# A change to a kernel

A Trainium2 kernel in Tile for eight cores. Each change is traced through the code before it is run; then its result is given, and at the end why.

## The inputs

From the reference program:

~~~python
kernel_name = 'mk_conv_preact_d2_conv_nchw512_6dc32e'
_drawn_inputs = setup_float32
def setup_float32(seed: int = 0):
    np.random.seed(seed)
    _w = jnp.asarray
    def _rec_inputs():
        import jax
        import jax.numpy as jnp
        _gk = jax.random.key(0)
        x = -9.26e-05 + 0.9999 * jax.random.normal(jax.random.fold_in(_gk, 1), (32, 512, 48, 48), jnp.float32)
        return x
    x = _rec_inputs()
    def _L0_conv_setup():
        import jax, jax.numpy as jnp
        import numpy as np
        K = 3
        M = 4
        key = jax.random.key(0)
        ks = jax.random.split(key, 10)
        N, C, H, W = (32, 512, 48, 48)
        Cm = C // M
        P = 512
        sc = 0.05
        x = jax.random.normal(ks[0], (N, C, H, W), jnp.float32)
        Wc = jax.random.normal(ks[1], (Cm, C), jnp.float32) * sc
        bc = jax.random.normal(ks[2], (Cm,), jnp.float32) * sc
        Wkk = jax.random.normal(ks[3], (K * K,), jnp.float32) * sc
        bkk = jax.random.normal(ks[4], (K * K,), jnp.float32) * sc
        Wck = jax.random.normal(ks[5], (Cm, 2), jnp.float32) * sc
        bck = jax.random.normal(ks[6], (Cm,), jnp.float32) * sc
        b_ad = jax.random.normal(ks[7], (Cm,), jnp.float32) * sc
        Wf = jax.random.normal(ks[8], (P, Cm), jnp.float32) * sc
        bf = jax.random.normal(ks[9], (P,), jnp.float32) * sc
        return {'x': x, 'Wc': Wc, 'bc': bc, 'Wkk': Wkk, 'bkk': bkk, 'Wck': Wck, 'bck': bck, 'b_ad': b_ad, 'Wf': Wf, 'bf': bf}
    _L0_conv_all = _L0_conv_setup()
    _L0_conv_in = {k: v for k, v in _L0_conv_all.items() if k in ('Wc', 'bc', 'Wkk', 'bkk', 'Wck', 'bck', 'b_ad', 'Wf', 'bf', )}
    del _L0_conv_all
    def _L1_conv_setup():
        import jax, jax.numpy as jnp
        import numpy as np
        key = jax.random.key(0)
        k1, k2 = jax.random.split(key)
        B, Cin, Cout, K, H, W = (32, 16, 16, 3, 256, 256)
        x = jax.random.normal(k1, (1, B * Cin, H, W), dtype=jnp.float32)
        kernels = jax.random.normal(k2, (B * Cout, Cin, K, K), dtype=jnp.float32)
        return {'x': x, 'kernels': kernels, 'batch_size': B}
    _L1_conv_all = _L1_conv_setup()
    _L1_conv_in = {k: v for k, v in _L1_conv_all.items() if k in ('kernels', )}
    del _L1_conv_all
    return {
        "x": x,
        "L0_conv_Wc": _L0_conv_in["Wc"],
        "L0_conv_bc": _L0_conv_in["bc"],
        "L0_conv_Wkk": _L0_conv_in["Wkk"],
        "L0_conv_bkk": _L0_conv_in["bkk"],
        "L0_conv_Wck": _L0_conv_in["Wck"],
        "L0_conv_bck": _L0_conv_in["bck"],
        "L0_conv_b_ad": _L0_conv_in["b_ad"],
        "L0_conv_Wf": _L0_conv_in["Wf"],
        "L0_conv_bf": _L0_conv_in["bf"],
        "L1_conv_kernels": _L1_conv_in["kernels"],
    }
def setup_float32(seed=0):
    import zlib
    import numpy as np
    out = dict(_drawn_inputs(seed))
    spreads = {}
    factors = {'L0_conv_bc': 8.0,
     'L0_conv_Wkk': 64.0,
     'L0_conv_bkk': 27.782,
     'L0_conv_b_ad': 44.279,
     'L0_conv_bf': 24.515}
    for name, (base, spread) in spreads.items():
        noise = np.random.default_rng([zlib.crc32(name.encode()), seed]).standard_normal(out[name].shape)
        drawn = base * np.exp(spread * noise) if base else spread * noise
        out[name] = jnp.asarray(drawn.astype(out[name].dtype))
    for name, factor in factors.items():
        out[name] = (out[name] * factor).astype(out[name].dtype)
    return out
def setup_inputs():
    return {k: jnp.asarray(v).astype(jnp.bfloat16) for k, v in setup_float32(0).items()}
~~~

## The kernel

This version passes the check below.

~~~python
import concourse.bass as bass
import concourse.tile as tile
from concourse import mybir
from concourse.libnrt import (
    PhysicalAddress,
    get_dma_mask_from_physical,
    logical_to_physical_core_id,
)
BF = mybir.dt.bfloat16
F32 = mybir.dt.float32
ALU = mybir.AluOpType
ACT = mybir.ActivationFunctionType
AX = mybir.AxisListType
ENG = mybir.EngineType
NS = 4
NB = 4
HW = 2304
CH = [(0, 10), (10, 10), (20, 10), (30, 10), (40, 8)]
TAPS = [(-1, -1), (-1, 0), (-1, 1), (0, -1), (0, 1), (1, -1), (1, 0), (1, 1), (0, 0)]
def input_shard_spec():
    return {"x": (("core_a", "core_b", "hbm"), None, None, None)}
def _select(nc, t, pattern, conds, base_val):
    nc.gpsimd.memset(t, base_val)
    for base, mult, steps in conds:
        nc.gpsimd.affine_select(t, t, [[s, n] for s, n in zip(steps, pattern)], ALU.is_ge, 0.0, base=base,
                                channel_multiplier=mult)
def kernel(tc, ins, outs):
    nc = tc.nc
    out = outs[0]
    x = ins["x"]
    from contextlib import ExitStack
    with ExitStack() as es:
        wp = es.enter_context(tc.sbuf_pool(name="wts", bufs=1))
        xp = es.enter_context(tc.sbuf_pool(name="xp", bufs=1))
        sp = es.enter_context(tc.sbuf_pool(name="work", bufs=1))
        st = es.enter_context(tc.sbuf_pool(name="stat", bufs=2))
        rp = es.enter_context(tc.sbuf_pool(name="recv", bufs=1))
        su = es.enter_context(tc.sbuf_pool(name="setup", bufs=1))
        psA = es.enter_context(tc.psum_pool(name="psA", bufs=2))
        psL = es.enter_context(tc.psum_pool(name="psL", bufs=4))
        psS = es.enter_context(tc.psum_pool(name="psS", bufs=2))
        slots = [[rp.tile([128, HW], BF, name=f"slot{c}_{i}") for i in range(2)] for c in range(1, 8)]
        _compute(tc, nc, ins, x, wp, xp, sp, st, su, psA, psL, psS, out, slots)
def _compute(tc, nc, ins, x, wp, xp, sp, st, su, psA, psL, psS, out, slots, exchange=True):
        X = [[xp.tile([128, HW], BF, name=f"X{s}_{b}") for b in range(NB)] for s in range(NS)]
        def load(s):
            for b in range(NB):
                nc.sync.dma_start(X[s][b][:], x[s, b * 128:(b + 1) * 128].rearrange("c h w -> c (h w)"))
        load(0)
        wc_sb = su.tile([128, 512], BF, name="wc_sb")
        nc.sync.dma_start(wc_sb[:], ins["L0_conv_Wc"][:, :])
        k_sb = su.tile([128, 4, 144], BF, name="k_sb")
        nc.sync.dma_start(k_sb[:], ins["L1_conv_kernels"].rearrange("(b p) i k l -> p b (i k l)", p=128))
        wf_sb = su.tile([128, 4, 128], BF, name="wf_sb")
        nc.sync.dma_start(wf_sb[:], ins["L0_conv_Wf"].rearrange("(b p) c -> p b c", p=128))
        vr = wp.tile([6, 128], BF, name="vr")
        nc.sync.dma_start(vr[0:1, :], ins["L0_conv_bc"][:].unsqueeze(0))
        nc.sync.dma_start(vr[1:2, :], ins["L0_conv_b_ad"][:].unsqueeze(0))
        nc.sync.dma_start(vr[2:6, :], ins["L0_conv_bf"].rearrange("(b p) -> b p", p=128))
        for s in range(1, NS):
            load(s)
        ones_f = wp.tile([128, 1], F32, name="ones_f")
        nc.vector.memset(ones_f[:], 1.0)
        warm = wp.tile([128, 1], F32, name="warm")
        nc.scalar.activation(warm[:], ones_f[:], ACT.Abs_reciprocal_sqrt)
        eps = wp.tile([128, 1], F32, name="eps")
        nc.vector.memset(eps[:], 1e-5)
        identb = wp.tile([128, 128], BF, name="identb")
        _select(nc, identb[:], [128], [(0, 1, [-1]), (0, -1, [1])], 1.0)
        lr = su.tile([1, 2, 9], BF, name="lr")
        nc.gpsimd.dma_start(lr[:, 0, :], ins["L0_conv_Wkk"][:].unsqueeze(0))
        nc.gpsimd.dma_start(lr[:, 1, :], ins["L0_conv_bkk"][:].unsqueeze(0))
        wr = su.tile([1, 384], BF, name="wr")
        nc.gpsimd.dma_start(wr[:, 0:256], ins["L0_conv_Wck"].rearrange("o j -> (o j)").unsqueeze(0))
        nc.gpsimd.dma_start(wr[:, 256:384], ins["L0_conv_bck"][:].unsqueeze(0))
        G16 = wp.tile([128, 8, 16], F32, name="G16")
        _select(nc, G16[:], [8, 16], [(0, 1, [-16, 0]), (15, -1, [16, 0])], 1.0 / 16.0)
        Gn = wp.tile([128, 128], F32, name="Gn")
        nc.gpsimd.tensor_scalar(Gn[:], G16[:].rearrange("p a b -> p (a b)"), 1.0 / 2304.0, None, op0=ALU.mult)
        bd = wp.tile([128, 4, 16], BF, name="bd")
        bd2 = su.tile([128, 4, 16], BF, name="bd2")
        nc.gpsimd.tensor_scalar(bd2[:], G16[:, 4:8, :], 16.0, None, op0=ALU.mult)
        nc.gpsimd.tensor_scalar(bd[:], G16[:, 0:4, :], 16.0, None, op0=ALU.mult)
        nc.gpsimd.tensor_tensor(bd[:], bd[:], bd2[:], ALU.add)
        s64 = wp.tile([128, 64], BF, name="s64")
        nc.gpsimd.tensor_tensor(s64[:], identb[:, 0:64], identb[:, 64:128], ALU.add)
        hm = wp.tile([128, 2], F32, name="hm")
        _select(nc, hm[:], [2], [(0, 1, [-64]), (63, -1, [64])], 1.0)
        ones_r = wp.tile([1, 16], BF, name="ones_r")
        nc.vector.memset(ones_r[:], 1.0)
        L = su.tile([1, 3, 9, 12], BF, name="L")
        nc.gpsimd.memset(L[:], 0.0)
        nc.gpsimd.memset(L[:, 1].rearrange("p t k -> p (t k)")[:, 1:108:13], 1.0)
        nc.gpsimd.memset(L[:, 2, :, 10:12], 1.0)
        nc.gpsimd.tensor_copy(L[:, 0, :, 0:1], lr[:, 0, :].unsqueeze(2))
        nc.gpsimd.tensor_copy(L[:, 0, :, 10:12], lr[:, 1, :].unsqueeze(2).broadcast_to([1, 9, 2]))
        W3 = su.tile([1, 3, 128], BF, name="W3")
        nc.gpsimd.tensor_copy(W3[:, 0:2, :], wr[:, 0:256].rearrange("p (o j) -> p j o", j=2))
        nc.gpsimd.tensor_copy(W3[:, 2, :], wr[:, 256:384])
        lom = wp.tile([12, 1], F32, name="lom")
        _select(nc, lom[:], [1], [(-11, 1, [0])], -1.0)
        fpad = [wp.tile([128, 50, 50], BF, name=f"fpad{i}") for i in range(2)]
        for f in fpad:
            nc.gpsimd.memset(f[:, 0:50:49, :], 0.0)
            nc.gpsimd.memset(f[:, 1:49, 0:50:49], 0.0)
        gsT = [wp.tile([12, 128], BF, name=f"gsT{i}") for i in range(2)]
        for g in gsT:
            nc.vector.memset(g[:], 1.0)
        vf = wp.tile([128, 6], F32, name="vf")
        bc, bad, bf = vf[:, 0:1], vf[:, 1:2], vf[:, 2:6]
        WcT = wp.tile([128, 4, 128], BF, name="WcT")
        WfT = wp.tile([128, 4, 128], BF, name="WfT")
        R = wp.tile([12, 9, 128], BF, name="R")
        L1W = wp.tile([128, 4, 9, 64], BF, name="L1W")
        KS = wp.tile([128, 4, 64], F32, name="KS")
        KS2 = wp.tile([128, 4, 2, 64], BF, name="KS2")
        def setup_w(which):
            if which == 0:
                pv = psS.tile([128, 6], BF, name="pv", tag="S")
                nc.tensor.transpose(pv[:], vr[:], identb[0:6, 0:6])
                nc.vector.tensor_copy(vf[:], pv[:])
            src, dst = ((wc_sb[:].rearrange("p (b c) -> p b c", b=4), WcT), (wf_sb[:], WfT))[which]
            pt = psA.tile([128, 4, 128], BF, name="pt", tag="A")
            for b in range(NB):
                nc.tensor.transpose(pt[:, b, :], src[:, b, :], identb[:])
            nc.scalar.copy(dst[:], pt[:])
        prs = []
        def setup_r_mm():
            Rh = st.tile([12, 9, 128], BF, name="Rh", tag="dW", bufs=1)
            for t in range(3):
                pr = psL.tile([12, 3, 128], F32, name="pr", tag="L")
                for u in range(3):
                    for j in range(3):
                        nc.tensor.matmul(pr[:, u, :], L[:, j, 3 * t + u, :], W3[:, j, :], start=j == 0, stop=j == 2)
                prs.append((pr, Rh))
        def setup_r_ev():
            for t in range(3):
                pr, Rh = prs[t]
                nc.scalar.copy(Rh[:, 3 * t:3 * t + 3, :], pr[:])
                nc.vector.scalar_tensor_tensor(R[:, 3 * t:3 * t + 3, :], Rh[:, 3 * t:3 * t + 3, :], lom[:], pr[:],
                                               ALU.mult, ALU.add)
        KE = sp.tile([128, 4, 9, 4, 16], BF, name="KE", tag="y")
        for b in range(NB):
            kv = k_sb[:, b, :].rearrange("p (i t) -> p t i", t=9)
            nc.gpsimd.tensor_copy(KE[:, b], kv.unsqueeze(2).broadcast_to([128, 9, 4, 16]))
        bdv = bd[:].rearrange("p g i -> p (g i)")
        order = [(dy + 1) * 3 + dx + 1 for (dy, dx) in TAPS]
        pas = {}
        def setup_l1_mm(b):
            pa = psL.tile([128, 8, 64], F32, name="pa", tag="L")
            pc = psS.tile([128, 64], F32, name="pc", tag="S")
            kv = KE[:, b].rearrange("p t g i -> p t (g i)")
            for t in range(9):
                for a in range(2):
                    dst = pc[64 * a:64 * a + 64, :] if t == 8 else pa[64 * a:64 * a + 64, t, :]
                    nc.tensor.matmul(dst, kv[:, order[t], :], identb[:, 64 * a:64 * a + 64], start=True, stop=True,
                                     tile_position=(0, 64 * a))
            pas[b] = (pa, pc)
        def setup_l1_ev(b):
            pa, pc = pas[b]
            nc.vector.tensor_tensor(L1W[:, b, 8, :], pc[:], bdv, ALU.mult)
            nc.vector.tensor_tensor(L1W[:, b, 0:8, :], pa[:], bdv.unsqueeze(1).broadcast_to([128, 8, 64]), ALU.mult)
            ks = KS[:, b, :]
            nc.gpsimd.tensor_tensor(ks, L1W[:, b, 0, :], L1W[:, b, 1, :], ALU.add)
            for t in range(2, 9):
                nc.gpsimd.tensor_tensor(ks, ks, L1W[:, b, t, :], ALU.add)
            for a in range(2):
                nc.gpsimd.tensor_scalar(KS2[:, b, a, :], ks, hm[:, a:a + 1], None, op0=ALU.mult)
        G16f = G16[:].rearrange("p a b -> p (a b)")
        class S:
            pass
        def stats0():
            c = S()
            c.sv = st.tile([128, 4, 12], F32, name="sv")
            nc.vector.memset(c.sv[:, :, 2:3], 0.0)
            pms = []
            prev = []
            for b in range(NB):
                xt = X[0][b]
                jk = sp.tile([128, HW], BF, name="jk0", tag="xpad", bufs=4)
                nc.scalar.activation(jk[:], xt[:], ACT.Square, scale=1.0 / 48.0, accum_out=c.sv[:, b, 1:2])
                pm = psL.tile([128, 128], F32, name="pm", tag="L")
                for q in range(18):
                    nc.tensor.matmul(pm[:], identb[:], xt[:, q * 128:(q + 1) * 128], start=q == 0, stop=q == 17)
                pms.append(pm[:])
                ops = [op for _, op in maxops(c, xt, b)]
                ops[0]()
                if prev:
                    prev.pop(0)()
                ops[1]()
                if prev:
                    prev.pop(0)()
                    mean(c, pms[b - 1], b - 1)
                    prev.pop(0)()
                prev = ops[2:]
            prev.pop(0)()
            mean(c, pms[3], 3)
            prev.pop(0)()
            prev.pop(0)()
            return c
        def mean_mm(c, s, b):
            if b == 0:
                c.pm = psS.tile([128, 4, 128], F32, name="pm4", tag="S")
            for q in range(18):
                nc.tensor.matmul(c.pm[:, b, :], identb[:], X[s][b][:, q * 128:(q + 1) * 128], start=q == 0,
                                 stop=q == 17)
        def mean(c, pm, b):
            jk2 = sp.tile([128, 128], BF, name="jk2", tag="jk2")
            nc.vector.tensor_scalar(jk2[:], pm, 1.0 / 2304.0, 0.0, op0=ALU.mult, op1=ALU.add,
                                    accum_out=c.sv[:, b, 0:1])
        def maxops(c, xt, b):
            src = xt[:].rearrange("p (a r w) -> p a (r w)", a=3, r=16)
            mx = sp.tile([128, 3, 384], BF, name="mx", bufs=2)
            def first():
                nc.vector.tensor_tensor(mx[:], src[:, :, 0:384], src[:, :, 384:768], ALU.max)
            def half(n):
                return lambda: nc.vector.tensor_tensor(mx[:, :, 0:n], mx[:, :, 0:n], mx[:, :, n:2 * n], ALU.max)
            def last():
                nc.vector.tensor_reduce(c.sv[:, b, 3:12], mx[:, :, 0:48].rearrange("p a (c w) -> p a c w", c=3),
                                        axis=AX.X, op=ALU.max)
            return [(0.67, first), (0.4, half(192)), (0.3, half(96)), (0.2, half(48)), (0.25, last)]
        def stats_tasks(s):
            c = S()
            c.sv = st.tile([128, 4, 12], F32, name="sv")
            dve, act = [], []
            for b in range(NB):
                xt = X[s][b]
                for k in range(2):
                    def square(xt=xt, b=b, k=k):
                        jk = sp.tile([128, 1152], BF, name="jk", tag="jk")
                        nc.scalar.activation(jk[:], xt[:, k * 1152:(k + 1) * 1152], ACT.Square, scale=1.0 / 48.0,
                                             accum_out=c.sv[:, b, 1 + k:2 + k])
                    act.append((1.1, square))
                box = []
                def start(xt=xt, b=b, box=box):
                    box.extend(op for _, op in maxops(c, xt, b))
                    box[0]()
                dve.append((0.67, start))
                for i, us in ((1, 0.4), (2, 0.3), (3, 0.2), (4, 0.25)):
                    dve.append((us, lambda i=i, box=box: box[i]()))
            return c, dve, act
        def norm(s, c, between=None):
            pg = psS.tile([128, 4, 3], F32, name="pg", tag="S")
            nc.tensor.matmul(pg[:], G16f, c.sv[:, :, 0:3], start=True, stop=True)
            if between:
                between()
            gm = st.tile([128, 4, 3], F32, name="gm")
            c.cv = st.tile([128, 4, 10], BF, name="cv")
            nc.vector.tensor_copy(gm[:], pg[:])
            nv = st.tile([128, 4], F32, name="nv")
            nc.vector.tensor_tensor(nv[:], gm[:, :, 0], gm[:, :, 0], ALU.mult)
            nc.vector.tensor_tensor(gm[:, :, 1], gm[:, :, 1], gm[:, :, 2], ALU.add)
            nc.vector.tensor_tensor(c.cv[:, :, 0], c.sv[:, :, 0], gm[:, :, 0], ALU.subtract)
            nc.vector.tensor_tensor(nv[:], nv[:], gm[:, :, 1], ALU.subtract)
            rstd = st.tile([128, 4], F32, name="rstd")
            nc.scalar.activation(rstd[:], nv[:], ACT.Abs_reciprocal_sqrt, scale=-1.0, bias=eps[:])
            nc.vector.tensor_tensor(c.cv[:, :, 1:10], c.sv[:, :, 3:12], gm[:, :, 0:1].broadcast_to([128, 4, 9]),
                                    ALU.subtract)
            c.nmb = st.tile([128, 2, 4], BF, name="nmb")
            nc.vector.tensor_scalar(c.nmb[:, 0, :], gm[:, :, 0], -1.0, None, op0=ALU.mult)
            c.Wcs = st.tile([128, 4, 128], BF, name="Wcs")
            for b in range(NB):
                nc.vector.tensor_scalar(c.Wcs[:, b, :], WcT[:, b, :], rstd[:, b:b + 1], None, op0=ALU.mult)
            nc.vector.scalar_tensor_tensor(c.nmb[:, 1, :], gm[:, :, 0], -1.0, c.nmb[:, 0, :], ALU.mult, ALU.subtract)
        def fbias(s, c):
            pf = psS.tile([128, 1], F32, name="pf", tag="S")
            for b in range(NB):
                for k in range(2):
                    nc.tensor.matmul(pf[:], c.Wcs[:, b, :], c.nmb[:, k, b:b + 1], start=(b == 0 and k == 0),
                                     stop=(b == NB - 1 and k == 1))
            c.fb = st.tile([128, 1], F32, name="fb")
            nc.vector.tensor_tensor(c.fb[:], pf[:], bc, ALU.add)
        def pooled(s, c):
            gT = gsT[s % 2]
            pq = psS.tile([128, 132], F32, name="pq", tag="S")
            for b in range(NB):
                nc.tensor.matmul(pq[0:10, 0:128], c.cv[:, b, :], c.Wcs[:, b, :], start=b == 0, stop=False)
            nc.tensor.matmul(pq[0:10, 0:128], ones_r[0:1, 0:10], vr[0:1, :], start=False, stop=True)
            nc.scalar.activation(gT[0:10, :], pq[0:10, 0:128], ACT.Relu)
        def fconv_mm(s, c, ci):
            r0, nr = CH[ci]
            pA = psA.tile([128, nr, 48], F32, name="pA", tag="A")
            for b in range(NB):
                nc.tensor.matmul(pA[:], c.Wcs[:, b, :], X[s][b][:, r0 * 48:(r0 + nr) * 48], start=b == 0,
                                 stop=b == NB - 1)
            return pA
        def fconv_ev(s, c, ci, pA):
            r0, nr = CH[ci]
            nc.scalar.activation(fpad[s % 2][:, 1 + r0:1 + r0 + nr, 1:49], pA[:], ACT.Relu, bias=c.fb[:])
        def dynw(s, c, t):
            if t == 0:
                c.dW = st.tile([128, 9, 128], BF, name="dW", tag="dW", bufs=1)
            pd = psL.tile([128, 3, 128], F32, name="pd", tag="L")
            nc.tensor.matmul(pd[:], gsT[s % 2][:], R[:, 3 * t:3 * t + 3, :], start=True, stop=True)
            nc.vector.tensor_scalar(c.dW[:, 3 * t:3 * t + 3, :], pd[:], 0.0, None, op0=ALU.max)
        SQ = (((0, 20), (20, 20), (40, 8)), ((0, 30), (30, 18)))
        def f1(s, c, b, i):
            r0, nr = CH[i]
            pX = psL.tile([128, nr, 48], F32, name="pX", tag="L")
            nc.tensor.matmul(pX[:], WfT[:, b, :], c.y[:, r0:r0 + nr, :], start=True, stop=True)
            nc.vector.scalar_tensor_tensor(
                c.xpad[b][:, 1 + r0:1 + r0 + nr, 1:49], pX[:], bf[:, b:b + 1],
                X[s][b][:, r0 * 48:(r0 + nr) * 48].rearrange("p (r w) -> p r w", w=48),
                ALU.add, ALU.add, accum_out=c.s1[b][:, i:i + 1])
        def sq(s, c, b, j):
            r0, nr = SQ[b > 0][j]
            jk = sp.tile([128, nr, 48], BF, name="jk3", tag="jk")
            nc.scalar.activation(jk[:], c.xpad[b][:, 1 + r0:1 + r0 + nr, 1:49], ACT.Square,
                                 accum_out=c.s1[b][:, 5 + j:6 + j])
        def dyn_mm(s, c, i):
            r0, nr = CH[i]
            fp = fpad[s % 2]
            pA = psA.tile([128, nr, 48], F32, name="pY", tag="A")
            for t in range(9):
                dy, dx = t // 3, t % 3
                nc.tensor.matmul(pA[:], c.dW[:, t, :], fp[:, r0 + dy:r0 + dy + nr, dx:dx + 48], start=t == 0,
                                 stop=t == 8)
            nc.scalar.activation(c.y[:, r0:r0 + nr, :], pA[:], ACT.Identity, bias=bad)
        def norm1_a(s, c, b):
            s1 = c.s1[b]
            pg1 = psS.tile([128, 8], F32, name="pg1", tag="S")
            e = 5 + len(SQ[b > 0])
            nc.tensor.matmul(pg1[:, 0:e], Gn[:], s1[:, 0:e], start=True, stop=True)
            m1 = st.tile([128, 2], F32, name="m1")
            nc.vector.reduce_sum(m1[:, 0:1], pg1[:, 0:5], axis=AX.X)
            nc.vector.reduce_sum(m1[:, 1:2], pg1[:, 5:e], axis=AX.X)
            nv1 = st.tile([128, 1], F32, name="nv1")
            nc.vector.scalar_tensor_tensor(nv1[:], m1[:, 0:1], m1[:, 0:1], m1[:, 1:2], ALU.mult, ALU.subtract)
            r1 = st.tile([128, 1], F32, name="r1")
            nc.scalar.activation(r1[:], nv1[:], ACT.Abs_reciprocal_sqrt, scale=-1.0, bias=eps[:])
            xpad = c.xpad[b]
            nc.scalar.activation(xpad[:, 0:50:49, :], m1[:, 0:1].unsqueeze(2).broadcast_to([128, 2, 50]), ACT.Copy)
            nc.scalar.activation(xpad[:, 1:49, 0:50:49], m1[:, 0:1].unsqueeze(2).broadcast_to([128, 48, 2]), ACT.Copy)
            c.n1[b] = (m1, r1)
        def norm1_b(s, c, b):
            m1, r1 = c.n1[b]
            KW = st.tile([128, 9, 64], BF, name="KW")
            nc.vector.tensor_scalar(KW[:, 0:8, :], L1W[:, b, 0:8, :], r1[:], None, op0=ALU.mult)
            nc.vector.scalar_tensor_tensor(KW[:, 8, :], L1W[:, b, 8, :], r1[:], s64[:], ALU.mult, ALU.add)
            nc.vector.scalar_tensor_tensor(m1[:, 0:1], m1[:, 0:1], -1.0, r1[:], ALU.mult, ALU.mult)
            mr = st.tile([128, 2], BF, name="mr")
            nc.vector.tensor_copy(mr[:, 0:1], m1[:, 0:1])
            nc.vector.tensor_tensor(mr[:, 1:2], m1[:, 0:1], mr[:, 0:1], ALU.subtract)
            c.kw[b] = (KW, mr)
        def conv1(s, c, b, hooks):
            xpad = c.xpad[b]
            KW, mr = c.kw[b]
            nb1 = st.tile([128, 2], F32, name="nb1")
            for k in range(3):
                pl = [psL.tile([128, 8, 48], F32, name=f"pl{a}", tag="L") for a in range(2)]
                for t, (dy, dx) in enumerate(TAPS):
                    for a in range(2):
                        for h in range(2):
                            r0 = 24 * h + 8 * k + 1 + dy
                            nc.tensor.matmul(
                                pl[a][64 * h:64 * h + 64], KW[64 * a:64 * a + 64, t, :],
                                xpad[64 * a:64 * a + 64, r0:r0 + 8, 1 + dx:49 + dx],
                                start=t == 0, stop=t == 8, tile_position=(64 * a, 64 * h))
                if k == 0:
                    pbz = psS.tile([128, 2], F32, name="pbz", tag="S")
                    for a in range(2):
                        for h in range(2):
                            for j in range(2):
                                nc.tensor.matmul(pbz[64 * h:64 * h + 64, a:a + 1], KS2[:, b, a, :], mr[:, j:j + 1],
                                                 start=j == 0, stop=j == 1, tile_position=(0, 64 * h))
                    nc.vector.tensor_copy(nb1[:], pbz[:])
                for a in range(2):
                    o = X[s][b][:, a * 1152 + k * 384:a * 1152 + (k + 1) * 384].rearrange("p (r w) -> p r w", w=48)
                    if (a + k) % 2 == 0 and (b % 2 or k):
                        nc.vector.tensor_scalar(o, pl[a][:], nb1[:, a:a + 1], None, op0=ALU.add)
                    else:
                        nc.scalar.activation(o, pl[a][:], ACT.Identity, bias=nb1[:, a:a + 1])
                hooks[k]()
        class Background:
            def __init__(self):
                self.q = ([], [])
                self.owed = [0.0, 0.0]
            def fill(self, dve, act):
                self.q = (dve, act)
                self.owed = [0.0, 0.0]
            def __call__(self, *us):
                for i in range(2):
                    self.owed[i] += us[i]
                    while self.q[i] and self.owed[i] > 0:
                        t, op = self.q[i].pop(0)
                        self.owed[i] -= t
                        op()
        bg = Background()
        with tc.manual_schedule(engines={ENG.PE, ENG.DVE, ENG.Activation}):
            c = stats0()
            setup_w(0)
            setup_l1_mm(0)
            setup_l1_ev(0)
            def gap():
                setup_r_mm()
                setup_l1_mm(1)
            norm(0, c, gap)
            for s in range(NS):
                n = None
                if s + 1 < NS:
                    n, dve, act = stats_tasks(s + 1)
                    bg.fill(dve, act)
                p0 = fconv_mm(s, c, 0)
                fbias(s, c)
                if s == 0:
                    setup_r_ev()
                    setup_l1_ev(1)
                fconv_ev(s, c, 0, p0)
                p1 = fconv_mm(s, c, 1)
                pooled(s, c)
                fconv_ev(s, c, 1, p1)
                for i in range(2, 5):
                    p = fconv_mm(s, c, i)
                    if s == 0 and i == 3:
                        setup_w(1)
                    dynw(s, c, i - 2)
                    fconv_ev(s, c, i, p)
                    if s > 0:
                        bg(0.7, 0.5)
                for i in range(5):
                    if i == 0:
                        if s == 0:
                            for b in range(2, 4):
                                setup_l1_mm(b)
                                setup_l1_ev(b)
                        c.y = sp.tile([128, 48, 48], BF, name="y", tag="y")
                        c.xpad = [sp.tile([128, 50, 50], BF, name="xpad", tag="xpad", bufs=4) for b in range(NB)]
                        c.s1 = [st.tile([128, 8], F32, name="s1", bufs=5) for b in range(NB)]
                        c.n1, c.kw = {}, {}
                    dyn_mm(s, c, i)
                    if i >= 1:
                        for b in range(2):
                            f1(s, c, b, i - 1)
                    if i in (2, 4):
                        sq(s, c, 0, i // 2 - 1)
                    if s > 0 or i < 3:
                        bg(0.7, 0.9 if i < 3 else 0)
                if n:
                    mean_mm(n, s + 1, 0)
                    mean_mm(n, s + 1, 1)
                f1(s, c, 0, 4)
                sq(s, c, 0, 2)
                f1(s, c, 1, 4)
                f1(s, c, 2, 0)
                if n:
                    mean_mm(n, s + 1, 2)
                norm1_a(s, c, 0)
                f1(s, c, 2, 1)
                sq(s, c, 1, 0)
                sq(s, c, 1, 1)
                if n:
                    mean_mm(n, s + 1, 3)
                norm1_b(s, c, 0)
                if n:
                    for b in range(NB):
                        mean(n, n.pm[:, b, :], b)
                def nothing():
                    pass
                def h00():
                    f1(s, c, 2, 2)
                    f1(s, c, 2, 3)
                def h01():
                    norm1_a(s, c, 1)
                    f1(s, c, 2, 4)
                    sq(s, c, 2, 0)
                    sq(s, c, 2, 1)
                def h02():
                    norm1_b(s, c, 1)
                    f1(s, c, 3, 0)
                    bg(0, 0.6)
                def h10():
                    f1(s, c, 3, 1)
                    f1(s, c, 3, 2)
                    bg(0, 0.6)
                def h11():
                    norm1_a(s, c, 2)
                    f1(s, c, 3, 3)
                    bg(0, 0.6)
                def h12():
                    norm1_b(s, c, 2)
                    f1(s, c, 3, 4)
                    sq(s, c, 3, 0)
                    sq(s, c, 3, 1)
                def h20():
                    bg(0.9, 1.1)
                def h21():
                    norm1_a(s, c, 3)
                    bg(0.7, 1.1)
                def h22():
                    norm1_b(s, c, 3)
                    bg(0.7, 1.1)
                def h30():
                    bg(99, 99)
                def h31():
                    if n:
                        norm(s + 1, n)
                conv1(s, c, 0, (h00, h01, h02))
                conv1(s, c, 1, (h10, h11, h12))
                conv1(s, c, 2, (h20, h21, h22))
                conv1(s, c, 3, (h30, h31, nothing))
                c = n
        if not exchange:
            return
        def store(n, b, t):
            for h in range(2):
                dst = out[n, b * 128:(b + 1) * 128].rearrange("(a c) r w -> c a (r w)", a=2)[:, :, h * 1152:(h + 1) * 1152]
                nc.sync.dma_start(dst, t[64 * h:64 * h + 64, :].rearrange("p (a j) -> p a j", a=2))
        allslots = [t[:] for pair in slots for t in pair]
        with tc.collective(replica_groups=[list(range(8))], sems=16, shared_outs=allslots) as cc:
            arr, credit = cc.sems[0:14], cc.sems[14:16]
            for arm in tc.SwitchCoreId([ENG.Pool, ENG.SP], n=512):
                rank = arm.logical % 8
                base = arm.logical - rank
                def addr(r):
                    phys = logical_to_physical_core_id(base + r, arm.node_id_4)
                    return PhysicalAddress.from_phys(phys, node_id=arm.node_id_4)
                me = addr(rank)
                if rank == 0:
                  with tc.manual_schedule(engines={ENG.Pool, ENG.SP}):
                    for i in range(NS * NB):
                        s, b = divmod(i, NB)
                        store(s, b, X[s][b])
                        for c in range(1, 8):
                            pa = addr(c)
                            slot = slots[c - 1][i % 2]
                            inc = bin(get_dma_mask_from_physical(pa.phys, me.phys)).count("1")
                            cc.wait_inc(arr[(c - 1) * 2 + i % 2], inc, acquire=[slot[:]])
                            store(c * NS + s, b, slot)
                            if i + 2 < NS * NB:
                                cc.remote_sem_update(credit[i % 2], pid=pa.pnc, routing_id=pa.rid,
                                                     dma_engine_mask=get_dma_mask_from_physical(me.phys, pa.phys),
                                                     release=[slot[:]])
                else:
                    z = addr(0)
                    mask = get_dma_mask_from_physical(me.phys, z.phys)
                    back = bin(get_dma_mask_from_physical(z.phys, me.phys)).count("1")
                    for i in range(NS * NB):
                        s, b = divmod(i, NB)
                        if i >= 2:
                            cc.wait_inc(credit[i % 2], back, block_collective=True)
                        cc.remote_dma(slots[rank - 1][i % 2][:], X[s][b][:], remote_sem=arr[(rank - 1) * 2 + i % 2],
                                      pid=z.pnc, routing_id=z.rid, dma_engine_mask=mask)
~~~

## The check

Each version is built for the chip and then run in the instruction-level simulator with its race detector on. The run must end, and the outputs must be finite and agree with the reference within bounds. A version can fail by a data race, a semaphore race, a deadlock, NaN or inf, wrong values, a read of memory that it has not written, or a refusal by the build. The simulator fills memory that was never written with NaN and refuses most reads of bytes that still belong to an earlier tile. Tile gives a tile its slot at its first write; tiles of one tag take their slots in the order in which the code first writes them, while other ready work may be reordered; a deadlock over slots is found when the kernel is built.

## Change 1, to the kernel above

~~~diff
--- before.py
+++ after.py
@@ -65,44 +65,48 @@
         nc.scalar.activation(warm[:], ones_f[:], ACT.Abs_reciprocal_sqrt)
         eps = wp.tile([128, 1], F32, name="eps")
         nc.vector.memset(eps[:], 1e-5)
+        ones_r = wp.tile([1, 16], BF, name="ones_r")
+        nc.vector.memset(ones_r[:], 1.0)
         identb = wp.tile([128, 128], BF, name="identb")
-        _select(nc, identb[:], [128], [(0, 1, [-1]), (0, -1, [1])], 1.0)
-        lr = su.tile([1, 2, 9], BF, name="lr")
-        nc.gpsimd.dma_start(lr[:, 0, :], ins["L0_conv_Wkk"][:].unsqueeze(0))
-        nc.gpsimd.dma_start(lr[:, 1, :], ins["L0_conv_bkk"][:].unsqueeze(0))
-        wr = su.tile([1, 384], BF, name="wr")
-        nc.gpsimd.dma_start(wr[:, 0:256], ins["L0_conv_Wck"].rearrange("o j -> (o j)").unsqueeze(0))
-        nc.gpsimd.dma_start(wr[:, 256:384], ins["L0_conv_bck"][:].unsqueeze(0))
         G16 = wp.tile([128, 8, 16], F32, name="G16")
-        _select(nc, G16[:], [8, 16], [(0, 1, [-16, 0]), (15, -1, [16, 0])], 1.0 / 16.0)
         Gn = wp.tile([128, 128], F32, name="Gn")
-        nc.gpsimd.tensor_scalar(Gn[:], G16[:].rearrange("p a b -> p (a b)"), 1.0 / 2304.0, None, op0=ALU.mult)
         bd = wp.tile([128, 4, 16], BF, name="bd")
         bd2 = su.tile([128, 4, 16], BF, name="bd2")
-        nc.gpsimd.tensor_scalar(bd2[:], G16[:, 4:8, :], 16.0, None, op0=ALU.mult)
-        nc.gpsimd.tensor_scalar(bd[:], G16[:, 0:4, :], 16.0, None, op0=ALU.mult)
-        nc.gpsimd.tensor_tensor(bd[:], bd[:], bd2[:], ALU.add)
         s64 = wp.tile([128, 64], BF, name="s64")
-        nc.gpsimd.tensor_tensor(s64[:], identb[:, 0:64], identb[:, 64:128], ALU.add)
         hm = wp.tile([128, 2], F32, name="hm")
-        _select(nc, hm[:], [2], [(0, 1, [-64]), (63, -1, [64])], 1.0)
-        ones_r = wp.tile([1, 16], BF, name="ones_r")
-        nc.vector.memset(ones_r[:], 1.0)
+        lr = su.tile([1, 2, 9], BF, name="lr")
+        wr = su.tile([1, 384], BF, name="wr")
         L = su.tile([1, 3, 9, 12], BF, name="L")
-        nc.gpsimd.memset(L[:], 0.0)
-        nc.gpsimd.memset(L[:, 1].rearrange("p t k -> p (t k)")[:, 1:108:13], 1.0)
-        nc.gpsimd.memset(L[:, 2, :, 10:12], 1.0)
-        nc.gpsimd.tensor_copy(L[:, 0, :, 0:1], lr[:, 0, :].unsqueeze(2))
-        nc.gpsimd.tensor_copy(L[:, 0, :, 10:12], lr[:, 1, :].unsqueeze(2).broadcast_to([1, 9, 2]))
         W3 = su.tile([1, 3, 128], BF, name="W3")
-        nc.gpsimd.tensor_copy(W3[:, 0:2, :], wr[:, 0:256].rearrange("p (o j) -> p j o", j=2))
-        nc.gpsimd.tensor_copy(W3[:, 2, :], wr[:, 256:384])
-        lom = wp.tile([12, 1], F32, name="lom")
-        _select(nc, lom[:], [1], [(-11, 1, [0])], -1.0)
-        fpad = [wp.tile([128, 50, 50], BF, name=f"fpad{i}") for i in range(2)]
-        for f in fpad:
-            nc.gpsimd.memset(f[:, 0:50:49, :], 0.0)
-            nc.gpsimd.memset(f[:, 1:49, 0:50:49], 0.0)
+        with tc.manual_schedule(engines={ENG.Pool}):
+            _select(nc, identb[:], [128], [(0, 1, [-1]), (0, -1, [1])], 1.0)
+            nc.gpsimd.dma_start(lr[:, 0, :], ins["L0_conv_Wkk"][:].unsqueeze(0))
+            nc.gpsimd.dma_start(lr[:, 1, :], ins["L0_conv_bkk"][:].unsqueeze(0))
+            nc.gpsimd.dma_start(wr[:, 0:256], ins["L0_conv_Wck"].rearrange("o j -> (o j)").unsqueeze(0))
+            nc.gpsimd.dma_start(wr[:, 256:384], ins["L0_conv_bck"][:].unsqueeze(0))
+            _select(nc, G16[:], [8, 16], [(0, 1, [-16, 0]), (15, -1, [16, 0])], 1.0 / 16.0)
+            nc.gpsimd.memset(L[:], 0.0)
+            nc.gpsimd.memset(L[:, 1].rearrange("p t k -> p (t k)")[:, 1:108:13], 1.0)
+            nc.gpsimd.memset(L[:, 2, :, 11:12], 1.0)
+            nc.gpsimd.tensor_copy(L[:, 0, :, 0:1], lr[:, 0, :].unsqueeze(2))
+            nc.gpsimd.tensor_copy(L[:, 0, :, 10:11], lr[:, 1, :].unsqueeze(2))
+            nc.gpsimd.tensor_copy(W3[:, 0:2, :], wr[:, 0:256].rearrange("p (o j) -> p j o", j=2))
+            nc.gpsimd.tensor_copy(W3[:, 2, :], wr[:, 256:384])
+            nc.gpsimd.tensor_scalar(bd2[:], G16[:, 4:8, :], 16.0, None, op0=ALU.mult)
+            nc.gpsimd.tensor_scalar(bd[:], G16[:, 0:4, :], 16.0, None, op0=ALU.mult)
+            nc.gpsimd.tensor_tensor(bd[:], bd[:], bd2[:], ALU.add)
+            fpad = [wp.tile([128, 50, 50], BF, name=f"fpad{i}") for i in range(2)]
+            nc.gpsimd.memset(fpad[0][:, 0:50:49, :], 0.0)
+            nc.gpsimd.memset(fpad[0][:, 1:49, 0:50:49], 0.0)
+            KE = sp.tile([128, 4, 9, 4, 16], BF, name="KE", tag="y")
+            for b in range(NB):
+                kv = k_sb[:, b, :].rearrange("p (i t) -> p t i", t=9)
+                nc.gpsimd.tensor_copy(KE[:, b], kv.unsqueeze(2).broadcast_to([128, 9, 4, 16]))
+            nc.gpsimd.tensor_tensor(s64[:], identb[:, 0:64], identb[:, 64:128], ALU.add)
+            nc.gpsimd.tensor_scalar(Gn[:], G16[:].rearrange("p a b -> p (a b)"), 1.0 / 2304.0, None, op0=ALU.mult)
+            _select(nc, hm[:], [2], [(0, 1, [-64]), (63, -1, [64])], 1.0)
+            nc.gpsimd.memset(fpad[1][:, 0:50:49, :], 0.0)
+            nc.gpsimd.memset(fpad[1][:, 1:49, 0:50:49], 0.0)
         gsT = [wp.tile([12, 128], BF, name=f"gsT{i}") for i in range(2)]
         for g in gsT:
             nc.vector.memset(g[:], 1.0)
@@ -126,23 +130,19 @@
             nc.scalar.copy(dst[:], pt[:])
         prs = []
         def setup_r_mm():
-            Rh = st.tile([12, 9, 128], BF, name="Rh", tag="dW", bufs=1)
             for t in range(3):
                 pr = psL.tile([12, 3, 128], F32, name="pr", tag="L")
                 for u in range(3):
                     for j in range(3):
                         nc.tensor.matmul(pr[:, u, :], L[:, j, 3 * t + u, :], W3[:, j, :], start=j == 0, stop=j == 2)
-                prs.append((pr, Rh))
+                prs.append(pr)
         def setup_r_ev():
             for t in range(3):
-                pr, Rh = prs[t]
-                nc.scalar.copy(Rh[:, 3 * t:3 * t + 3, :], pr[:])
-                nc.vector.scalar_tensor_tensor(R[:, 3 * t:3 * t + 3, :], Rh[:, 3 * t:3 * t + 3, :], lom[:], pr[:],
-                                               ALU.mult, ALU.add)
-        KE = sp.tile([128, 4, 9, 4, 16], BF, name="KE", tag="y")
-        for b in range(NB):
-            kv = k_sb[:, b, :].rearrange("p (i t) -> p t i", t=9)
-            nc.gpsimd.tensor_copy(KE[:, b], kv.unsqueeze(2).broadcast_to([128, 9, 4, 16]))
+                nc.scalar.copy(R[:, 3 * t:3 * t + 3, :], prs[t][:])
+        def keep_warm(n):
+            pw = psA.tile([128, 512], F32, name="pw", tag="A")
+            for _ in range(n):
+                nc.tensor.matmul(pw[:, 0:128], identb[:], identb[:], start=True, stop=True)
         bdv = bd[:].rearrange("p g i -> p (g i)")
         order = [(dy + 1) * 3 + dx + 1 for (dy, dx) in TAPS]
         pas = {}
@@ -174,15 +174,16 @@
             c.sv = st.tile([128, 4, 12], F32, name="sv")
             nc.vector.memset(c.sv[:, :, 2:3], 0.0)
             pms = []
+            pm4 = psS.tile([128, 4, 128], F32, name="pm0", tag="S")
             prev = []
             for b in range(NB):
                 xt = X[0][b]
                 jk = sp.tile([128, HW], BF, name="jk0", tag="xpad", bufs=4)
                 nc.scalar.activation(jk[:], xt[:], ACT.Square, scale=1.0 / 48.0, accum_out=c.sv[:, b, 1:2])
-                pm = psL.tile([128, 128], F32, name="pm", tag="L")
+                pm = pm4[:, b, :]
                 for q in range(18):
-                    nc.tensor.matmul(pm[:], identb[:], xt[:, q * 128:(q + 1) * 128], start=q == 0, stop=q == 17)
-                pms.append(pm[:])
+                    nc.tensor.matmul(pm, identb[:], xt[:, q * 128:(q + 1) * 128], start=q == 0, stop=q == 17)
+                pms.append(pm)
                 ops = [op for _, op in maxops(c, xt, b)]
                 ops[0]()
                 if prev:
@@ -219,7 +220,7 @@
                 nc.vector.tensor_reduce(c.sv[:, b, 3:12], mx[:, :, 0:48].rearrange("p a (c w) -> p a c w", c=3),
                                         axis=AX.X, op=ALU.max)
             return [(0.67, first), (0.4, half(192)), (0.3, half(96)), (0.2, half(48)), (0.25, last)]
-        def stats_tasks(s):
+        def stats_tasks(s, means):
             c = S()
             c.sv = st.tile([128, 4, 12], F32, name="sv")
             dve, act = [], []
@@ -238,6 +239,12 @@
                 dve.append((0.67, start))
                 for i, us in ((1, 0.4), (2, 0.3), (3, 0.2), (4, 0.25)):
                     dve.append((us, lambda i=i, box=box: box[i]()))
+                def dve_mean(xt=xt, b=b):
+                    jk2 = sp.tile([128, HW], BF, name="jk2", tag="jk2")
+                    nc.vector.tensor_scalar(jk2[:], xt[:], 1.0 / 2304.0, 0.0, op0=ALU.mult, op1=ALU.add,
+                                            accum_out=c.sv[:, b, 0:1])
+                if means:
+                    dve.append((1.27, dve_mean))
             return c, dve, act
         def norm(s, c, between=None):
             pg = psS.tile([128, 4, 3], F32, name="pg", tag="S")
@@ -386,119 +393,163 @@
                         self.owed[i] -= t
                         op()
         bg = Background()
+        def f_chunk(s, c, i):
+            p = fconv_mm(s, c, i)
+            if i == 0:
+                fbias(s, c)
+            fconv_ev(s, c, i, p)
+            if i == 1:
+                pooled(s, c)
         with tc.manual_schedule(engines={ENG.PE, ENG.DVE, ENG.Activation}):
             c = stats0()
+            setup_r_mm()
             setup_w(0)
-            setup_l1_mm(0)
-            setup_l1_ev(0)
             def gap():
-                setup_r_mm()
-                setup_l1_mm(1)
+                setup_l1_mm(0)
+                keep_warm(20)
             norm(0, c, gap)
+            setup_r_ev()
+            for i in range(5):
+                f_chunk(0, c, i)
+                if i >= 2:
+                    dynw(0, c, i - 2)
+                if i == 0:
+                    setup_l1_ev(0)
+                if 1 <= i <= 3:
+                    setup_l1_mm(i)
+                    setup_l1_ev(i)
+                if i == 3:
+                    setup_w(1)
+            n, dve, act = stats_tasks(1, False)
+            bg.fill(dve, act)
             for s in range(NS):
-                n = None
-                if s + 1 < NS:
-                    n, dve, act = stats_tasks(s + 1)
-                    bg.fill(dve, act)
-                p0 = fconv_mm(s, c, 0)
-                fbias(s, c)
-                if s == 0:
-                    setup_r_ev()
-                    setup_l1_ev(1)
-                fconv_ev(s, c, 0, p0)
-                p1 = fconv_mm(s, c, 1)
-                pooled(s, c)
-                fconv_ev(s, c, 1, p1)
-                for i in range(2, 5):
-                    p = fconv_mm(s, c, i)
-                    if s == 0 and i == 3:
-                        setup_w(1)
-                    dynw(s, c, i - 2)
-                    fconv_ev(s, c, i, p)
-                    if s > 0:
-                        bg(0.7, 0.5)
+                c.y = sp.tile([128, 48, 48], BF, name="y", tag="y")
+                c.xpad = [sp.tile([128, 50, 50], BF, name="xpad", tag="xpad", bufs=4) for b in range(NB)]
+                c.s1 = [st.tile([128, 8], F32, name="s1", bufs=5) for b in range(NB)]
+                c.n1, c.kw = {}, {}
                 for i in range(5):
-                    if i == 0:
-                        if s == 0:
-                            for b in range(2, 4):
-                                setup_l1_mm(b)
-                                setup_l1_ev(b)
-                        c.y = sp.tile([128, 48, 48], BF, name="y", tag="y")
-                        c.xpad = [sp.tile([128, 50, 50], BF, name="xpad", tag="xpad", bufs=4) for b in range(NB)]
-                        c.s1 = [st.tile([128, 8], F32, name="s1", bufs=5) for b in range(NB)]
-                        c.n1, c.kw = {}, {}
                     dyn_mm(s, c, i)
                     if i >= 1:
                         for b in range(2):
                             f1(s, c, b, i - 1)
                     if i in (2, 4):
                         sq(s, c, 0, i // 2 - 1)
-                    if s > 0 or i < 3:
-                        bg(0.7, 0.9 if i < 3 else 0)
-                if n:
-                    mean_mm(n, s + 1, 0)
-                    mean_mm(n, s + 1, 1)
+                    if s == 0:
+                        if i < 4:
+                            bg(0.8, 1.0 if i < 3 else 0)
+                    elif i < 2:
+                        bg(0.8, 0.6)
+                    elif i == 2:
+                        bg(99, 99)
+                    elif i == 3 and n:
+                        norm(s + 1, n)
+                later = n if s > 0 else None
+                if later:
+                    later.p = fconv_mm(s + 1, n, 0)
                 f1(s, c, 0, 4)
                 sq(s, c, 0, 2)
                 f1(s, c, 1, 4)
                 f1(s, c, 2, 0)
-                if n:
-                    mean_mm(n, s + 1, 2)
+                if later:
+                    fbias(s + 1, n)
+                    fconv_ev(s + 1, n, 0, later.p)
+                    p = fconv_mm(s + 1, n, 1)
+                    fconv_ev(s + 1, n, 1, p)
+                    p = fconv_mm(s + 1, n, 2)
+                elif n:
+                    mean_mm(n, s + 1, 0)
+                    mean_mm(n, s + 1, 1)
+                else:
+                    keep_warm(30)
                 norm1_a(s, c, 0)
                 f1(s, c, 2, 1)
                 sq(s, c, 1, 0)
                 sq(s, c, 1, 1)
-                if n:
+                if later:
+                    fconv_ev(s + 1, n, 2, p)
+                    f_chunk(s + 1, n, 3)
+                    f_chunk(s + 1, n, 4)
+                elif n:
+                    mean_mm(n, s + 1, 2)
                     mean_mm(n, s + 1, 3)
+                else:
+                    keep_warm(30)
                 norm1_b(s, c, 0)
-                if n:
+                if s == 0:
                     for b in range(NB):
                         mean(n, n.pm[:, b, :], b)
-                def nothing():
-                    pass
                 def h00():
+                    norm1_a(s, c, 1)
                     f1(s, c, 2, 2)
                     f1(s, c, 2, 3)
                 def h01():
-                    norm1_a(s, c, 1)
+                    norm1_b(s, c, 1)
                     f1(s, c, 2, 4)
                     sq(s, c, 2, 0)
                     sq(s, c, 2, 1)
                 def h02():
-                    norm1_b(s, c, 1)
                     f1(s, c, 3, 0)
-                    bg(0, 0.6)
+                    f1(s, c, 3, 1)
+                    if s == 0:
+                        bg(1.0, 0.6)
                 def h10():
-                    f1(s, c, 3, 1)
+                    norm1_a(s, c, 2)
                     f1(s, c, 3, 2)
-                    bg(0, 0.6)
+                    if s == 0:
+                        bg(1.0, 0.6)
                 def h11():
-                    norm1_a(s, c, 2)
+                    norm1_b(s, c, 2)
                     f1(s, c, 3, 3)
-                    bg(0, 0.6)
-                def h12():
-                    norm1_b(s, c, 2)
                     f1(s, c, 3, 4)
                     sq(s, c, 3, 0)
                     sq(s, c, 3, 1)
+                def h12():
+                    if s == 0:
+                        bg(99, 99)
+                    elif n:
+                        pooled(s + 1, n)
                 def h20():
-                    bg(0.9, 1.1)
+                    norm1_a(s, c, 3)
+                    if s == 0:
+                        norm(1, n)
+                    bg(0.6, 1.1)
                 def h21():
-                    norm1_a(s, c, 3)
-                    bg(0.7, 1.1)
+                    norm1_b(s, c, 3)
+                    if s == 0:
+                        f_chunk(1, n, 0)
+                    bg(1.3, 1.1)
                 def h22():
-                    norm1_b(s, c, 3)
-                    bg(0.7, 1.1)
+                    if s == 0:
+                        f_chunk(1, n, 1)
+                    if n:
+                        dynw(s + 1, n, 0)
+                    bg(1.3, 1.1)
                 def h30():
-                    bg(99, 99)
+                    if s == 0:
+                        f_chunk(1, n, 2)
+                    bg(2, 1.1)
                 def h31():
                     if n:
-                        norm(s + 1, n)
+                        dynw(s + 1, n, 1)
+                    if s == 0:
+                        f_chunk(1, n, 3)
+                    bg(1.6, 1.1)
+                def h32():
+                    if n:
+                        dynw(s + 1, n, 2)
+                    if s == 0:
+                        f_chunk(1, n, 4)
+                    bg(1.5, 1.1)
                 conv1(s, c, 0, (h00, h01, h02))
                 conv1(s, c, 1, (h10, h11, h12))
+                if s + 2 < NS:
+                    nn, dve, act = stats_tasks(s + 2, True)
+                    bg.fill(dve, act)
+                else:
+                    nn = None
                 conv1(s, c, 2, (h20, h21, h22))
-                conv1(s, c, 3, (h30, h31, nothing))
-                c = n
+                conv1(s, c, 3, (h30, h31, h32))
+                c, n = n, nn
         if not exchange:
             return
         def store(n, b, t):
~~~

### Trace

1. The diff, hunk by hunk.
   - Setup: `ones_r` moves up. The Pool work goes into `manual_schedule(engines={ENG.Pool})`, with `KE` (tag "y") and `fpad` inside it. `L` column 10 loses its `L[:, 2]` one, column 11 loses `bkk`, and `lom` goes.
   - `setup_r_mm`/`setup_r_ev`: `Rh` goes and `R` is copied straight from `pr`. `keep_warm` writes a psA tile `pw`.
   - `stats0`: four psL tiles become one psS tile `pm0`.
   - `stats_tasks`: gains `means`, with `dve_mean` using a `[128, HW]` `jk2`.
   - Main loop: the f, pooled and dynw work of image s+1 moves into image s. `norm1_a`/`norm1_b` move earlier, and statistics for s+2 start before `conv1(s, c, 2, ...)`.

2. Pool block. Do all readers find their bytes? `identb`, `G16`, `L`, `W3`, `bd`, `KE`, `s64`, `Gn`, `hm` and both `fpad` borders are each written once, after their sources. `L[:, 0, :, 10:11]` is [1,9,1], and so is `lr[:, 1, :].unsqueeze(2)`. Pool waits only for its own earlier instructions, DMAs included, and for `k_sb`, loaded on the sync queue, which waits for no Pool result. No Pool operand is PSUM. `KE` keeps its name, and its later reader `setup_l1_mm` sees the same variable.

3. Value of `R`. Before, row 10 was round(bkk·W0 + bck) and row 11 the residue. Now column 10 holds `bkk` at j=0 only, so row 10 is bkk·Wck[:,0]. Column 11 holds 1 at j=2 only, so row 11 is bck. The diagonal `1:108:13` hits t·12+t+1, that is columns 1 to 9, and leaves both alone. `gsT` rows 10 and 11 stay 1.0 from the memset, since `pooled` writes only `gT[0:10, :]`. The sum over both rows is the same bias, with each term rounded to bf16. Rows 0 to 9 were already rounded so. No large value change follows.

4. `pm0`. Group b uses columns 128b to 128b+127 of one 2 KiB bank. Group 1's `start` clears bits while group 0 is complete: does that spoil group 0? The Trainium skill's PSUM page says the bits are cleared and not the data, and the groups do not interleave. `mean(c, pms[b-1], b-1)` reads on VectorE the bank into which TensorE wrote group b; the next write, group b+1, comes later in the code. Tile orders two engines on one bank within a tensor, so each pair is serialised with no cycle: group 2 waits for mean(0), which waits for group 1 at most. Each group reaches its mean in turn, and b=3 closes after the loop.

5. PSUM slots in the prologue.
   - psS (2): `pm0`, `pv`, `pg`, `pc0`. `pg` takes `pm0`'s slot after mean(3). `pc0` takes `pv`'s after the copy to `vf`. `pf` takes `pg`'s, freed by the `gm` copy before it. `pc0` is read in `setup_l1_ev(0)` at i=0, before `pq` at i=1.
   - psL (4): three `pr` plus `pa0`, exactly four. `setup_r_ev` frees three before any further L tile, and later `pa` tiles are evacuated at once.
   - psA (2): `pt`, `pw`, then the `pA` tiles and, at i=3, a second `pt` from `setup_w(1)`, each evacuated. `pw` has no reader, so its last matmul ends it.
   No wait points forward in program order.

6. Prologue dependencies. `dynw(0, c, 0)` at i=2 needs `gsT[0]` (pooled at i=1), `R` (copied before the loop) and a `dW` slot, no longer shared with `Rh`. `WfT` comes from `setup_w(1)` at i=3, before the first `f1`. `y` shares its slot with `KE`, whose last reader `setup_l1_mm(3)` at i=3 precedes `dyn_mm`.

7. s=0. `n` is the statistics of image 1 without means. `sv` columns 1 and 2 come from the two squares, 3 to 11 from the reduce, and column 0 from `mean_mm`/`mean`. `bg(99, 99)` in h12 drains the queues before h20 calls `norm(1, n)`. `n.pm` holds one S slot while `norm1_a(s, c, 0)` uses the other for `pg1`; the means run after `norm1_b(0)`, and then `conv1` takes `pbz`. h21 runs chunk 0 with `fbias`; h22 runs chunk 1 with `pooled`, then `dynw` 0; h30, h31 and h32 run chunks 2, 3, 4 and `dynw` 1, 2. Everything `dyn_mm(1, ...)` reads is written.

8. `sv` rotation: `sv(2)` is first written by `bg` in h20, after `norm(1)`. It takes the slot of `sv(0)`, whose last reader was `norm(0)`. `bg.fill` replaces a queue already emptied in h12, so no task is lost.

9. s=1. The queue holds image 2 with means; `bg(99, 99)` at i=2 drains it, and `norm(2)` follows at i=3. `Wcs(2)`, `cv(2)` and `nmb(2)` take image 0's slots, free since `pooled(0)` and chunk 4 of image 0. Chunks 0 to 4 of image 2 are written to `fpad[0]`, last read by `dyn_mm(0, ...)`. `pooled(2)` in h12 precedes `dynw(2, n, 0)` in h22. `dW` has one slot, but `dW(1)` was last read in `dyn_mm(1, c, 4)`. At s=2 the same holds for image 3, and `nn` is None. At s=3 `n` is None: the `if n` and `elif n` lines skip, and `keep_warm(30)` runs twice. `bg` pops from empty lists harmlessly.

10. `norm1` order.
    - b=1: `f1` 0 to 4 and both `sq(1, ...)` precede h00.
    - b=2: `f1` 2,0 and 2,1, then h00 and h01 with both squares, before h10.
    - b=3: 3,0 and 3,1 in h02, 3,2 in h10, 3,3 and 3,4 and the squares in h11, before h20.
    `norm1_b` of 1, 2 and 3 sits in h01, h11 and h21, each before its `conv1`. `KW(2)` needs `KW(0)` free: `conv1(0)` is over in h11. `m1(2)` needs `m1(0)`, last read in `norm1_b(0)`. `conv1(s, b)` overwrites `X[s][b]` only after all five `f1` of that b. Do the early chunks see overwritten input? They read `X[s+1]`, untouched until `conv1(s+1)`.

11. SBUF space, since `jk2` grows by 4352 B. Bytes per partition, padded to 32:
    - X 16·4608 = 73728 and slots 14·4608 = 64512.
    - work: 4608 (y) + 4·5024 (xpad) + 4608 (jk2) + 2·2304 (mx) + 2880 (jk) = 36800.
    - stat: Wcs 2048, KW 2304, dW 2304, sv 384, cv 192, s1 160, gm 128, nine pairs of 64 = 576: 8096.
    - wts: fpad 10048, L1W 4608, R 2304, WcT and WfT 2048, KS and KS2 2048, G16 and Gn 1024, gsT 512, identb and vr 512, bd and s64 256, six small tiles 192 (`ones_f`, `warm`, `eps`, `hm`, `ones_r`, `vf`): 23552.
    - setup: 1024+1152+1024+64+768+128+672+768 = 5600.
    Total 212288 against 208 KiB = 212992, which the skill's SBUF page gives as approximate. It fits by 704 B; builder constants are not in the sum.

12. `dve_mean`: bf16 in, bf16 junk out, fp32 accumulator to `sv`; one SBUF tensor input on VectorE, legal. `setup_r_ev` is a ScalarE read of PSUM with a bf16 SBUF output, also legal.

13. Weighing. No order, slot or value fault was found. The riskiest new access is the read of `pm0` during later groups, closed by the same-bank ordering and by `start` clearing only bits. The remaining doubt is the 704 B space margin, which would show as a build refusal. The forecast is a pass.

Verdict before the run: it passes the check (chance of passing: 82 in 100).

### Result

The version passed the check.

## Why change 1 passed

A near version deadlocked:

~~~text
concourse.bass_interp.DeadlockException: Deadlock detected!
Tile pc_569 (needed by I-586, InstMatmult from kernel.py::156) is waiting for a slot of tag 'S' of pool 'psS' (bufs=2); all of that tag's slots are held by pc_510, pc_540.
If the tiles on a line above must be live at the same time, raise bufs= for their tag or give some of them another tag.
Core 0, ins I-587, InstMatmult from kernel.py::156 deadlocked waiting for instruction I-586, InstMatmult from kernel.py::156 to start in instruction I-587
Core 0, ins I-589, InstMatmult from kernel.py::129 deadlocked waiting for instruction I-587, InstMatmult from kernel.py::156 to start in instruction I-589
[cut]
~~~

From that version to this one:

~~~diff
--- before.py
+++ after.py
@@ -418,8 +418,7 @@
                 if 1 <= i <= 3:
                     setup_l1_mm(i)
+                    setup_l1_ev(i)
                 if i == 3:
                     setup_w(1)
-            for b in range(1, 4):
-                setup_l1_ev(b)
             n, dve, act = stats_tasks(1, False)
             bg.fill(dve, act)
~~~

The place nearest to breaking is the two-slot tag "S" of `psS` in the prologue loop. `setup_l1_mm(i)` takes an L slot for `pa` and an S slot for `pc`; both are freed only when `setup_l1_ev(i)` has read them. In the passing version `setup_l1_ev(i)` follows at once, and `setup_l1_ev(0)` stands at i=0, so `pf`, `pq` and each `pc` find a slot.

The near version moved the three evacuations into `for b in range(1, 4): setup_l1_ev(b)` after the loop. Then `pc` of b=1 and of b=2 stayed live, and the matmul of `setup_l1_mm(3)` asked for a third S slot. `manual_schedule` keeps PE and DVE in code order, so the evacuations on DVE that would free a slot stand behind `dynw` work, and PE cannot pass the blocked matmul. The message names tag 'S' of 'psS' (bufs=2), held by `pc_510` and `pc_540`, with `pc_569` waiting. The message gives only the tile names; in the code they are b=1, 2 and 3, since `setup_l1_ev(0)` at i=0 stands in both versions and frees the `pc` of b=0.

The rule, a tile waits for a free slot of its tag, comes from the message. The Trainium skill's PSUM page gives the eight banks the three pools share.

On a chip. No chip run of this version is shown, and a pass in the simulator leaves that open.

The trace in hindsight. Step 5 decided it: "later `pa` tiles are evacuated at once" is the line that separates the two versions, though that step dwelt on `pc0` and did not count `pc` of b=1 to 3 in psS.

False steps. Step 2 says that the tiles "are each written once"; `L`, `bd` and every tile made by `_select` take several writes, but all of them come before the readers, so its conclusion stands. Step 9 says that `bg` "pops from empty lists harmlessly"; the guard `while self.q[i]` means that it pops nothing. Step 5's list for psS is incomplete, as said above, but the pairings that it names hold.

The pass settles the space doubt of step 11 for the build. No step rested on left-out lines.

To carry over. When evacuations of PSUM tiles are moved relative to the matmuls that fill them under `manual_schedule`, count for every tag, not only the largest tile's, how many tiles are live at each new allocation against `bufs`.
